# A change to a kernel

A Trainium2 kernel in raw Bass. Each change is traced through the code before it is run; then its result is given, and at the end why.

## The inputs

From the reference program:

~~~python
kernel_name = 'mk_dlrm_tower_d1_rec_r8_1a7abc'
~~~

The reference program's inputs, by name, type and shape:

~~~text
dense_ctx: float32 [512, 16]
ids: int32 [512, 39]
tbl_0: float32 [12500, 16]
tbl_1: float32 [12500, 16]
tbl_2: float32 [1250, 16]
tbl_3: float32 [1250, 16]
tbl_4: float32 [1000, 16]
tbl_5: float32 [1000, 16]
tbl_6: float32 [1250, 16]
tbl_7: float32 [125000, 16]
tbl_8: float32 [12500, 16]
tbl_9: float32 [1250, 16]
tbl_10: float32 [1250, 16]
tbl_11: float32 [1000, 16]
tbl_12: float32 [1250, 16]
tbl_13: float32 [1250, 16]
tbl_14: float32 [125000, 16]
tbl_15: float32 [1000, 16]
tbl_16: float32 [12500, 16]
tbl_17: float32 [1250, 16]
tbl_18: float32 [1250, 16]
tbl_19: float32 [125000, 16]
tbl_20: float32 [125000, 16]
tbl_21: float32 [1250, 16]
tbl_22: float32 [12500, 16]
tbl_23: float32 [12500, 16]
tbl_24: float32 [125000, 16]
tbl_25: float32 [12500, 16]
tbl_26: float32 [12500, 16]
tbl_27: float32 [12500, 16]
tbl_28: float32 [1250, 16]
tbl_29: float32 [125000, 16]
tbl_30: float32 [12500, 16]
tbl_31: float32 [125000, 16]
tbl_32: float32 [1000, 16]
tbl_33: float32 [1000, 16]
tbl_34: float32 [125000, 16]
tbl_35: float32 [1250, 16]
tbl_36: float32 [125000, 16]
tbl_37: float32 [125000, 16]
tbl_38: float32 [12500, 16]
W_top1: float32 [400, 512]
b_top1: float32 [512]
W_top2: float32 [512, 256]
b_top2: float32 [256]
W_top3: float32 [256, 1]
L0_rec_W0: float32 [128, 1521]
L0_rec_b0: float32 [128]
L0_rec_W1: float32 [128, 4992]
L0_rec_b1: float32 [128]
L0_rec_W2: float32 [128, 4992]
L0_rec_b2: float32 [128]
~~~

## The kernel

This version passes the check below.

~~~python
from contextlib import ExitStack
import numpy as np
import concourse.bass as bass
from concourse import mybir
F32 = mybir.dt.float32
F32R = mybir.dt.float32r
I32 = mybir.dt.int32
U32 = mybir.dt.uint32
ALU = mybir.AluOpType
ACT = mybir.ActivationFunctionType
AX = mybir.AxisListType
P = 128
B, F, D, H = 512, 39, 16, 128
FI, FO = 4, -(-F // 4)
FP = FI * FO
F1 = F + 1
CB = P // FI
COLS = CB * D
CHUNKS = B // CB
GB = P // D
GROUPS = CB // GB
R0 = F + 1
K0 = 3 * R0
T0 = (F // 2 + 1 + 2) // 3
COPIES = -(-(2 * R0 + F + 3 * T0) // F)
HID1, HID2, DENSE = 512, 256, 16
XT = 4
W1_PARTS = 3
C_FI, C_B, C_MASK = 0, FI, FI + CB
C_ID = C_MASK + GB
C_ALL = C_ID + P
JB = 4
OWNERS = "ADADAADADA"
BLOCKS = len(OWNERS)
HALF = BLOCKS // 2
NA, ND = OWNERS.count("A"), OWNERS.count("D")
NA0, ND0 = OWNERS[:HALF].count("A"), OWNERS[:HALF].count("D")
YA, YD = 3, 2
assert NA % YA == 0 and ND % YD == 0 and JB * BLOCKS >= F > JB * (BLOCKS - 1)
S_BIAS = JB * HALF
S_HALF = S_BIAS + 1
S_SUM = S_HALF + F - JB * HALF
SLOTS = S_SUM + 1
L0_TILES, L0_PRODS = 4, 2
L0_AFTER = ((0, 3), (0, 8), (1, 3), (1, 8), (2, 3), (2, 8), (3, 1))
LAY_AFTER, X0T_AFTER, G_AFTER = (0, 5), (1, 5), 6
DIAG_AFTER = {0: 0, 2: 1, 4: 2, 6: 3}
def fields_of(q):
    return range(JB * q, min(JB * q + JB, F))
def slot_of(q):
    return JB * q if q < HALF else S_HALF + JB * (q - HALF)
def uses_before(i, ring, x):
    if i >= ring:
        return T0 * x + i - ring + 1
    return 0 if isinstance(x, int) and x == 0 else T0 * (x - 1) + range(i, T0, ring)[-1] + 1
def wait_done(engine, semaphore, count):
    if not (isinstance(count, int) and count <= 0):
        engine.wait_ge(semaphore, count)
def build(nc, a):
    ctx = ExitStack()
    with ctx:
        def sb(name, shape, dt=F32):
            return ctx.enter_context(nc.sbuf_tensor(name, shape, dt))
        def ps(name, shape=(P, 512), dt=F32):
            return ctx.enter_context(nc.psum_tensor(name, list(shape), dt))
        def sem(name):
            return ctx.enter_context(nc.semaphore(name))
        const = sb("const", [P, C_ALL])
        rows = sb("rows", [P, CHUNKS, FO], I32)
        first_row = sb("first_row", [P, FO], I32)
        emb = sb("emb", [P, 2, FO * D])
        wide = sb("wide", [P, D, FP])
        x0 = sb("x0", [FP, COLS])
        x0t = sb("x0t", [P, XT, GROUPS * F1])
        w0 = sb("w0", [K0, T0, H])
        w1h = sb("w1h", [P, F * H], F32R)
        w1l = sb("w1l", [P, F * H], F32R)
        w2 = sb("w2", [P, F, H])
        x0a = sb("x0a", [K0, COLS])
        tiles = sb("tiles", [K0, L0_TILES, COLS])
        prod0 = sb("prod0", [K0, L0_PRODS, COLS])
        x1 = sb("x1", [P, COLS])
        x1h = sb("x1h", [P, COLS], F32R)
        x1l = sb("x1l", [P, COLS], F32R)
        prods = sb("prods", [P, SLOTS, H])
        x2t = sb("x2t", [P, GROUPS, H])
        diag = sb("diag", [P, 2, GB, F1])
        gram = sb("gram", [P, F1, B])
        z = sb("z", [P, 2, B])
        wt3 = sb("wt3", [P, HID2 // P])
        bias = sb("bias", [P, 2])
        bias2d = sb("bias2d", [P, 1])
        bt1 = sb("bt1", [P, HID1 // P])
        bt2 = sb("bt2", [P, HID2 // P])
        y = sb("y", [1, B])
        w0ab = gram[0:K0, 0:4, :].rearrange("p j b -> p (j b)")[:, 0:2 * T0 * H].rearrange("p (i n) -> p i n", i=2)
        after = prods[:, :, :].rearrange("p s h -> p (s h)")
        wt1 = after[:, 0:3 * HID1].rearrange("p (i n) -> p i n", i=3)
        wt2 = after[:, 3 * HID1:3 * HID1 + HID1 // P * HID2].rearrange("p (i n) -> p i n", i=HID1 // P)
        at = 3 * HID1 + HID1 // P * HID2
        wt1d, dense = after[0:DENSE, at:at + HID1], after[0:DENSE, at + HID1:at + HID1 + B]
        h1, h2 = gram[:, 0:4, :], gram[:, 4:6, :]
        scratch = nc.dram_tensor("x0_rows", (CHUNKS, COPIES * F, COLS), F32, kind="Internal").ap()
        acc0, misc, gps = ps("acc0"), ps("misc"), ps("gps")
        ya = [ps(f"ya{i}") for i in range(YA)]
        yd = [ps(f"yd{i}") for i in range(YD)]
        ids_in, const_in, w0_in, w1_in, w2_in = (sem(n) for n in ("ids_in", "const_in", "w0_in", "w1_in", "w2_in"))
        bias_in, mlp_in, out_done = sem("bias_in"), sem("mlp_in"), sem("out_done")
        gathered = [sem(f"gathered{i}") for i in range(2)]
        tile_in = [sem(f"tile_in{i}") for i in range(L0_TILES)]
        bias2d_ready = sem("bias2d_ready")
        w0_ready = sem("w0_ready")
        w1h_ready, w1_split = sem("w1h_ready"), sem("w1_split")
        rows_ready = sem("rows_ready")
        ones_ready = sem("ones_ready")
        wide_ready = sem("wide_ready")
        lay_done, x0_ready = sem("lay_done"), sem("x0_ready")
        scratch_in = sem("scratch_in")
        x0a_in = sem("x0a_in")
        prod0_ready, l0_done = sem("prod0_ready"), sem("l0_done")
        x1_ready = sem("x1_ready")
        x1h_front, x1h_back = sem("x1h_front"), sem("x1h_back")
        x1_front, x1_back = sem("x1_front"), sem("x1_back")
        z_sums = sem("z_sums")
        ya_ready, yd_ready = sem("ya_ready"), sem("yd_ready")
        ya_used, yd_used = sem("ya_used"), sem("yd_used")
        sums_done = sem("sums_done")
        x0t_done, x0t_ready = sem("x0t_done"), sem("x0t_ready")
        diag_ready = sem("diag_ready")
        g_done, g_ready = sem("g_done"), sem("g_ready")
        tail_mm, tail_act = sem("tail_mm"), sem("tail_act")
        FRONT, BACK = slice(0, (GROUPS - 1) * P), slice((GROUPS - 1) * P, COLS)
        def chunk_rows(c):
            return scratch[bass.ds(c, 1), :, :].rearrange("c r n -> (c r) n")
        def turned(c):
            return x0t[:, bass.ds(c & (XT - 1), 1), :].rearrange("p c n -> p (c n)")
        def w1_part(i):
            return slice(i * F // W1_PARTS * H, (i + 1) * F // W1_PARTS * H)
        hid, hid2 = (acc0, misc, gps, yd[1]), ya[0:2]
        block = ctx.enter_context(nc.Block())
        @block.sync
        def _(sp):
            def load_layer0(x):
                ready, free = 16 * (x + 1), T0 * x
                if not isinstance(x, int):
                    free = sp.to_reg(free)
                sp.wait_ge(scratch_in, ready)
                wait_done(sp, prod0_ready, free)
                for u in range(3):
                    sp.dma_start(x0a[u * R0:(u + 1) * R0, :], chunk_rows(x)[0:R0, :]).then_inc(x0a_in, 16)
                for i in range(T0):
                    wait_done(sp, prod0_ready, uses_before(i, L0_TILES, x))
                    sp.dma_start(tiles[:, i % L0_TILES, :],
                                 chunk_rows(x)[3 * i:3 * i + K0, :]).then_inc(tile_in[i % L0_TILES], 16)
            sp.dma_start(rows[:, :, :], a["ids"]).then_inc(ids_in, 16)
            sp.dma_start(first_row[:, :], a["first_row"]).then_inc(ids_in, 16)
            sp.dma_start(const[:, :], a["const"]).then_inc(const_in, 16)
            sp.dma_start(w0ab, a["w0ab"]).then_inc(w0_in, 16)
            for i, name in enumerate(("b0", "b2")):
                sp.dma_start(bias[:, i:i + 1], a[name].rearrange("(p o) -> p o", o=1)).then_inc(bias_in, 16)
            sp.dma_start(prods[:, S_BIAS, :], a["b1"].rearrange("(o h) -> o h", o=1).to_broadcast([P, H])
                         ).then_inc(bias_in, 16)
            sp.dma_start(w2[:, :, :], a["w1"]).then_inc(w1_in, 16)
            load_layer0(0)
            load_layer0(1)
            sp.wait_ge(w1_split, W1_PARTS)
            sp.dma_start(w2[:, :, :], a["w2"]).then_inc(w2_in, 16)
            with sp.Fori(2, CHUNKS) as x:
                load_layer0(x)
            sp.dma_start(wt3[:, :], a["w_top3"]).then_inc(mlp_in, 16)
            sp.dma_start(bt1[:, :], a["b_top1"]).then_inc(mlp_in, 16)
            sp.dma_start(bt2[:, :], a["b_top2"]).then_inc(mlp_in, 16)
            sp.wait_ge(sums_done, 2 * GROUPS * CHUNKS)
            sp.dma_start(wt1, a["W_top1"][0:3 * H, :].rearrange("(i p) n -> p i n", p=P)).then_inc(mlp_in, 16)
            sp.dma_start(wt1d, a["W_top1"][3 * H:, :]).then_inc(mlp_in, 16)
            sp.dma_start(dense, a["dense_t"]).then_inc(mlp_in, 16)
            sp.dma_start(wt2, a["W_top2"].rearrange("(i p) n -> p i n", p=P)).then_inc(mlp_in, 16)
            sp.wait_ge(tail_act, 8)
            sp.dma_start(a["out"].rearrange("b o -> o b"), y[:, :]).then_inc(out_done, 16)
            sp.wait_ge(out_done, 16)
        @block.gpsimd
        def _(pool):
            def gather(c, fo_range):
                for fo in fo_range:
                    pool.indirect_dma_start(
                        emb[:, c % 2, fo * D:(fo + 1) * D], None, a["tables"],
                        bass.IndirectOffsetOnAxis(ap=rows[:, c, fo:fo + 1].bitcast(U32), axis=0),
                    ).then_inc(gathered[c % 2], 16)
            def widen(c):
                pool.wait_ge(gathered[c % 2], 16 * FO * (c // 2 + 1))
                if c:
                    pool.wait_ge(lay_done, c)
                e = emb[:, c % 2, :].rearrange("p (f d o) -> p d f o", d=D, o=1).to_broadcast([P, D, FO, FI])
                mask = const[:, C_FI:C_FI + FI].rearrange("p (d f o) -> p d f o", d=1, f=1)
                pool.tensor_tensor(wide[:, :, :].rearrange("p d (f o) -> p d f o", o=FI), e,
                                   mask.to_broadcast([P, D, FO, FI]), ALU.mult).then_inc(wide_ready, 1)
            def multiply(x, i):
                if i == 0:
                    pool.wait_ge(x0a_in, 3 * 16 * (x + 1))
                slot = i % L0_TILES
                pool.wait_ge(tile_in[slot], 16 * (x * len(range(slot, T0, L0_TILES)) + i // L0_TILES + 1))
                wait_done(pool, l0_done, uses_before(i, L0_PRODS, x))
                pool.tensor_tensor(prod0[:, i % L0_PRODS, :], tiles[:, slot, :], x0a[:, :],
                                   ALU.mult).then_inc(prod0_ready, 1)
            def block_diagonal(c, g):
                n = GROUPS * c + g
                pool.wait_ge(x0t_ready, c + 1)
                wait_done(pool, g_done, n - 1)
                row = x0t[:, c % XT, g * F1:(g + 1) * F1].rearrange("p (o j) -> p o j", o=1)
                mask = const[:, C_MASK:C_MASK + GB].rearrange("p (b o) -> p b o", o=1)
                pool.tensor_tensor(diag[:, n % 2, :, :], row.to_broadcast([P, GB, F1]),
                                   mask.to_broadcast([P, GB, F1]), ALU.mult).then_inc(diag_ready, 1)
            pool.wait_ge(ids_in, 2 * 16)
            base = first_row[:, :].rearrange("p (o f) -> p o f", o=1).to_broadcast([P, CHUNKS, FO])
            pool.tensor_tensor(rows[:, :, :], rows[:, :, :], base, ALU.add).then_inc(rows_ready, 1)
            pool.wait_ge(rows_ready, 1)
            gather(0, range(FO))
            gather(1, range(FO))
            pool.memset(x0t[:, :, :].rearrange("p c (g j) -> p (c g) j", j=F1)[:, :, F:F1], 1.0).then_inc(ones_ready, 1)
            pool.wait_ge(const_in, 16)
            pool.wait_ge(ones_ready, 1)
            widen(0)
            widen(1)
            gather(2, range(FO))
            for i in range(T0):
                multiply(0, i)
            for c in range(CHUNKS):
                if c + 2 < CHUNKS:
                    widen(c + 2)
                for i in range(T0):
                    if c + 1 < CHUNKS:
                        multiply(c + 1, i)
                    if i in DIAG_AFTER:
                        block_diagonal(c, DIAG_AFTER[i])
                    if c + 3 < CHUNKS and 2 * i < FO:
                        gather(c + 3, range(2 * i, 2 * i + 2))
        @block.tensor
        def _(pe):
            def lay_out(c):
                pe.wait_ge(wide_ready, c + 1)
                for d in range(D):
                    mm = pe.matmul(misc[0:FP, d * CB:(d + 1) * CB], wide[:, d, :], const[:, C_B:C_B + CB],
                                   start=True, stop=True)
                mm.then_inc(lay_done, 1)
            def turn_x0(c):
                pe.wait_ge(x0_ready, c + 1)
                for g in range(GROUPS):
                    mm = pe.matmul(misc[:, g * F:(g + 1) * F], x0[0:F, g * P:(g + 1) * P],
                                   const[0:F, C_ID:C_ID + F], start=True, stop=True)
                mm.then_inc(x0t_done, 1)
            def layer0(x, i):
                pe.wait_ge(prod0_ready, T0 * x + i + 1)
                if i == 0:
                    wait_done(pe, x1_ready, x)
                pe.matmul(acc0[:, :], w0[:, i, :], prod0[:, i % L0_PRODS, :],
                          start=(i == 0), stop=(i == T0 - 1)).then_inc(l0_done, 1)
            def gram_group(n, g):
                pe.wait_ge(sums_done, 2 * n + 2)
                pe.wait_ge(diag_ready, n + 1)
                wait_done(pe, g_ready, n)
                pe.matmul(gps[:, 0:GB * F1], x2t[:, g, :],
                          diag[:, g % 2, :, :].rearrange("p b j -> p (b j)"),
                          start=True, stop=True).then_inc(g_done, 1)
            def layer1_block(n, g, q):
                k = OWNERS[:q].count(OWNERS[q])
                if OWNERS[q] == "A":
                    out, ready = ya[k % YA], ya_ready
                    wait_done(pe, ya_used, NA * n + k - YA + 1)
                else:
                    out, ready = yd[k % YD], yd_ready
                    wait_done(pe, yd_used, ND * n + k - YD + 1)
                fields = fields_of(q)
                cols = slice(fields[0] * H, (fields[-1] + 1) * H)
                xs, out = slice(g * P, (g + 1) * P), out[:, 0:len(fields) * H]
                pe.matmul(out, x1h[:, xs], w1h[:, cols], start=True, stop=False)
                pe.matmul(out, x1h[:, xs], w1l[:, cols], start=False, stop=False)
                pe.matmul(out, x1l[:, xs], w1h[:, cols], start=False, stop=True).then_inc(ready, 1)
            def chunk(c, prev, nxt, lay):
                for g in range(GROUPS):
                    if g == 0:
                        pe.wait_ge(x1_front, c + 1)
                    if g == GROUPS - 1:
                        pe.wait_ge(x1_back, c + 1)
                    for q in range(BLOCKS):
                        layer1_block(GROUPS * c + g, g, q)
                        if nxt and (g, q) in L0_AFTER:
                            layer0(c + 1, L0_AFTER.index((g, q)))
                        if lay and (g, q) == LAY_AFTER:
                            pe.wait_ge(x0t_ready, c + 2)
                            lay_out(c + 2)
                        if lay and (g, q) == X0T_AFTER:
                            turn_x0(c + 2)
                        if q == G_AFTER and (g or prev):
                            gram_group(GROUPS * c + g - 1, (g - 1) % GROUPS)
            pe.wait_ge(const_in, 16)
            lay_out(0)
            turn_x0(0)
            pe.wait_ge(x0t_ready, 1)
            lay_out(1)
            turn_x0(1)
            pe.wait_ge(w0_ready, 1)
            for i in range(T0):
                layer0(0, i)
            pe.wait_ge(w1_split, W1_PARTS)
            chunk(0, False, True, True)
            with pe.Fori(1, CHUNKS - 2) as c:
                chunk(c, True, True, True)
            chunk(CHUNKS - 2, True, True, False)
            chunk(CHUNKS - 1, True, False, False)
            gram_group(GROUPS * CHUNKS - 1, GROUPS - 1)
            l2 = yd[0]
            pe.wait_ge(w2_in, 16)
            pe.wait_ge(g_ready, GROUPS * CHUNKS)
            for j in range(F):
                mm = pe.matmul(l2[:, :], w2[:, j, :], gram[:, j, :], start=(j == 0), stop=(j == F - 1))
            mm.then_inc(tail_mm, 1)
            pe.wait_ge(mlp_in, 7 * 16)
            pe.wait_ge(z_sums, CHUNKS)
            for m, out in enumerate(hid):
                cols = slice(m * P, (m + 1) * P)
                pe.matmul(out[:, :], wt1[:, 0, cols], z[:, 0, :], start=True, stop=False)
                pe.matmul(out[:, :], wt1[:, 1, cols], gram[:, F, :], start=False, stop=False)
                pe.matmul(out[:, :], wt1d[:, cols], dense, start=False, stop=False)
            pe.wait_ge(tail_act, 1)
            for m, out in enumerate(hid):
                pe.matmul(out[:, :], wt1[:, 2, m * P:(m + 1) * P], z[:, 1, :],
                          start=False, stop=True).then_inc(tail_mm, 1)
            for i in range(HID1 // P):
                pe.wait_ge(tail_act, 2 + i)
                for m, out in enumerate(hid2):
                    mm = pe.matmul(out[:, :], wt2[:, i, m * P:(m + 1) * P], h1[:, i, :],
                                   start=(i == 0), stop=(i == HID1 // P - 1))
                    if i == HID1 // P - 1:
                        mm.then_inc(tail_mm, 1)
            for i in range(HID2 // P):
                pe.wait_ge(tail_act, 6 + i)
                mm = pe.matmul(l2[0:1, :], wt3[:, i:i + 1], h2[:, i, :],
                               start=(i == 0), stop=(i == HID2 // P - 1))
            mm.then_inc(tail_mm, 1)
        @block.vector
        def _(dve):
            def multiply(c, g, q):
                n, k, fields = GROUPS * c + g, OWNERS[:q].count("D"), fields_of(q)
                w, slot, at = len(fields), slot_of(q), g * F1 + fields[0]
                dve.wait_ge(yd_ready, ND * n + k + 1)
                if k in (0, ND0):
                    wait_done(dve, sums_done, 2 * n + (1 if k else 0) - 1)
                dve.tensor_tensor(prods[:, slot:slot + w, :],
                                  yd[k % YD][:, 0:w * H].rearrange("p (j h) -> p j h", h=H),
                                  turned(c)[:, at:at + w].rearrange("p (j o) -> p j o", o=1).to_broadcast([P, w, H]),
                                  ALU.mult).then_inc(yd_used, 1)
            def sum_half(c, g, half):
                n = GROUPS * c + g
                dve.wait_ge(ya_used, NA * n + (NA if half else NA0))
                dve.wait_ge(yd_used, ND * n + (ND if half else ND0))
                if half:
                    dve.wait_ge(sums_done, 2 * n + 1)
                    wait_done(dve, g_done, n - GROUPS + 1)
                    src, out = prods[:, S_HALF:SLOTS, :], x2t[:, g, :]
                else:
                    src, out = prods[:, 0:S_HALF, :], prods[:, S_SUM, :]
                dve.tensor_reduce(out, src.rearrange("p s h -> p h s"), AX.X, ALU.add).then_inc(sums_done, 1)
            def split_x1(c, cols, high, done):
                dve.wait_ge(high, c + 1)
                dve.tensor_tensor(x1l[:, cols], x1[:, cols], x1h[:, cols].bitcast(F32),
                                  ALU.subtract).then_inc(done, 1)
            def sum_dims(c):
                dve.tensor_reduce(z[:, 0, bass.ds(c * CB, CB)].rearrange("p (g b) -> p g b", g=GROUPS),
                                  x1[:, :].rearrange("p (g d b) -> p g b d", g=GROUPS, d=D), AX.X,
                                  ALU.add).then_inc(z_sums, 1)
            def chunk(c, prev, nxt):
                for g in range(GROUPS):
                    first = True
                    for half in range(2):
                        own = [q for q in range(half * HALF, (half + 1) * HALF) if OWNERS[q] == "D"]
                        for q in own:
                            multiply(c, g, q)
                            if q != own[0]:
                                continue
                            if half:
                                sum_half(c, g, 0)
                            elif g:
                                sum_half(c, g - 1, 1)
                            elif prev:
                                sum_half(c - 1, GROUPS - 1, 1)
                            if (g, half) == (0, 0):
                                split_x1(c, BACK, x1h_back, x1_back)
                            if (g, half) == (1, 0):
                                sum_dims(c)
                            if nxt and (g, half) == (GROUPS - 1, 1):
                                split_x1(c + 1, FRONT, x1h_front, x1_front)
            dve.wait_ge(w0_in, 16)
            dve.tensor_tensor(w0[:, :, :].rearrange("p s h -> p (s h)"), w0ab[:, 0], w0ab[:, 1],
                              ALU.add).then_inc(w0_ready, 1)
            w1 = w2[:, :, :].rearrange("p j h -> p (j h)")
            for i in range(W1_PARTS):
                dve.wait_ge(w1h_ready, i + 1)
                dve.tensor_tensor(w1l[:, w1_part(i)], w1[:, w1_part(i)], w1h[:, w1_part(i)].bitcast(F32),
                                  ALU.subtract).then_inc(w1_split, 1)
            dve.wait_ge(bias_in, 3 * 16)
            split_x1(0, FRONT, x1h_front, x1_front)
            chunk(0, False, True)
            with dve.Fori(1, CHUNKS - 1) as c:
                chunk(c, True, True)
            chunk(CHUNKS - 1, True, False)
            sum_half(CHUNKS - 1, GROUPS - 1, 1)
        @block.scalar
        def _(act):
            def evacuate_layout(c):
                act.wait_ge(lay_done, c + 1)
                wait_done(act, x0t_done, c)
                wait_done(act, scratch_in, 16 * c)
                act.activation(x0[:, :].rearrange("p (g d b) -> p g d b", g=GROUPS, d=D),
                               misc[0:FP, :].rearrange("p (d g b) -> p g d b", d=D, b=GB),
                               ACT.Copy).then_inc(x0_ready, 1)
                act.wait_ge(x0_ready, c + 1)
                act.dma_start(chunk_rows(c).rearrange("(u j) n -> j u n", u=COPIES),
                              x0[0:F, :].rearrange("p (u n) -> p u n", u=1).to_broadcast([F, COPIES, COLS]),
                              ).then_inc(scratch_in, 16)
            def evacuate_x0t(c):
                act.wait_ge(x0t_done, c + 1)
                act.activation(turned(c).rearrange("p (g j) -> p g j", j=F1)[:, :, 0:F],
                               misc[:, 0:GROUPS * F].rearrange("p (g j) -> p g j", j=F),
                               ACT.Copy).then_inc(x0t_ready, 1)
            def evacuate_x1(c):
                act.wait_ge(l0_done, T0 * (c + 1))
                wait_done(act, z_sums, c)
                act.activation(x1[:, :], acc0[:, :], ACT.Identity, bias=bias[:, 0:1]).then_inc(x1_ready, 1)
                act.wait_ge(x1_ready, c + 1)
                act.activation(x1h[:, FRONT], x1[:, FRONT], ACT.Copy).then_inc(x1h_front, 1)
            def split_back(c):
                wait_done(act, ya_ready, NA * GROUPS * c)
                act.activation(x1h[:, BACK], x1[:, BACK], ACT.Copy).then_inc(x1h_back, 1)
            def evacuate_gram(n):
                act.wait_ge(g_done, n + 1)
                act.activation(gram[:, :, bass.ds(n * GB, GB)],
                               gps[:, 0:GB * F1].rearrange("p (b j) -> p j b", b=GB),
                               ACT.Copy).then_inc(g_ready, 1)
            def multiply(c, g, q):
                n, k = GROUPS * c + g, OWNERS[:q].count("A")
                act.wait_ge(ya_ready, NA * n + k + 1)
                if k in (0, NA0):
                    wait_done(act, sums_done, 2 * n + (1 if k else 0) - 1)
                for i, j in enumerate(fields_of(q)):
                    mm = act.activation(prods[:, slot_of(q) + i, :], ya[k % YA][:, i * H:(i + 1) * H], ACT.Copy,
                                        scale=turned(c)[:, g * F1 + j:g * F1 + j + 1])
                mm.then_inc(ya_used, 1)
            def chunk(c, prev, nxt, lay):
                split_back(c)
                for g in range(GROUPS):
                    for q in range(BLOCKS):
                        if OWNERS[q] == "A":
                            multiply(c, g, q)
                        if lay and (g, q) == (LAY_AFTER[0], LAY_AFTER[1] + 2):
                            evacuate_layout(c + 2)
                        if lay and (g, q) == (X0T_AFTER[0], X0T_AFTER[1] + 2):
                            evacuate_x0t(c + 2)
                        if q == G_AFTER + 1 and (g or prev):
                            evacuate_gram(GROUPS * c + g - 1)
                        if nxt and (g, q) == (L0_AFTER[-1][0], L0_AFTER[-1][1] + 1):
                            evacuate_x1(c + 1)
            act.wait_ge(bias_in, 3 * 16)
            act.mul(bias2d[:, :], bias[:, 1:2], float(D)).then_inc(bias2d_ready, 1)
            evacuate_layout(0)
            evacuate_x0t(0)
            evacuate_layout(1)
            evacuate_x0t(1)
            act.wait_ge(w1_in, 16)
            w1 = w2[:, :, :].rearrange("p j h -> p (j h)")
            for i in range(W1_PARTS):
                act.activation(w1h[:, w1_part(i)], w1[:, w1_part(i)], ACT.Copy).then_inc(w1h_ready, 1)
            evacuate_x1(0)
            chunk(0, False, True, True)
            with act.Fori(1, CHUNKS - 2) as c:
                chunk(c, True, True, True)
            chunk(CHUNKS - 2, True, True, False)
            chunk(CHUNKS - 1, True, False, False)
            evacuate_gram(GROUPS * CHUNKS - 1)
            act.wait_ge(tail_mm, 1)
            act.wait_ge(bias2d_ready, 1)
            act.activation(z[:, 1, :], yd[0][:, :], ACT.Identity, bias=bias2d[:, 0:1]).then_inc(tail_act, 1)
            act.wait_ge(mlp_in, 7 * 16)
            for m, src in enumerate(hid):
                act.wait_ge(tail_mm, 2 + m)
                act.activation(h1[:, m, :], src[:, :], ACT.Relu, bias=bt1[:, m:m + 1]).then_inc(tail_act, 1)
            for m, src in enumerate(hid2):
                act.wait_ge(tail_mm, 6 + m)
                act.activation(h2[:, m, :], src[:, :], ACT.Relu, bias=bt2[:, m:m + 1]).then_inc(tail_act, 1)
            act.wait_ge(tail_mm, 8)
            act.activation(y[:, :], yd[0][0:1, :], ACT.Copy).then_inc(tail_act, 1)
def constants():
    pack = np.zeros((P, C_ALL), np.float32)
    for row in range(P):
        pack[row, C_FI + row // CB] = 1.0
        pack[row, C_B + row % CB] = 1.0
        pack[row, C_MASK + row % GB] = 1.0
        pack[row, C_ID + row] = 1.0
    return pack
def layer0_layout(w):
    w = w.reshape(H, F, F)
    pair = np.zeros((K0, 2, T0, H), np.float32)
    i = np.arange(F)
    for tile in range(T0):
        for u in range(3):
            shift = 3 * tile + u
            if shift > F // 2:
                continue
            pair[R0 * u:R0 * u + F, 0, tile] = w[:, i, (i + shift) % F].T
            if shift:
                pair[R0 * u:R0 * u + F, 1, tile] = w[:, (i + shift) % F, i].T
    return pair.reshape(K0, 2, T0 * H)
def kernel(**inputs):
    import concourse.bacc as bacc
    from concourse.bass_utils import run_bass_kernel_spmd
    def host(name):
        return np.ascontiguousarray(np.asarray(inputs[name]))
    tables = [host(f"tbl_{f}") for f in range(F)]
    starts = np.cumsum([0] + [len(t) for t in tables])
    field = np.minimum(np.arange(FP), F - 1).reshape(FO, FI)
    arrays = {
        "tables": np.concatenate(tables),
        "ids": host("ids").reshape(CHUNKS, CB, F)[:, :, field].transpose(3, 1, 0, 2).reshape(P, CHUNKS, FO),
        "first_row": np.repeat(starts[field.T].astype(np.int32), CB, axis=0),
        "const": constants(),
        "w0ab": layer0_layout(host("L0_rec_W0")),
        "w1": host("L0_rec_W1").reshape(H, F, H).transpose(2, 1, 0),
        "w2": host("L0_rec_W2").reshape(H, F, H).transpose(2, 1, 0),
        "b0": host("L0_rec_b0"), "b1": host("L0_rec_b1"), "b2": host("L0_rec_b2"),
        "W_top1": host("W_top1"), "W_top2": host("W_top2"),
        "dense_t": host("dense_ctx").T,
        "w_top3": host("W_top3").reshape(HID2 // P, P).T,
        "b_top1": host("b_top1").reshape(HID1 // P, P).T,
        "b_top2": host("b_top2").reshape(HID2 // P, P).T,
    }
    nc = bacc.Bacc("TRN2", target_bir_lowering=False, num_devices=1)
    aps = {}
    for name in arrays:
        arrays[name] = np.ascontiguousarray(arrays[name])
        aps[name] = nc.dram_tensor(f"in_{name}", arrays[name].shape, mybir.dt.from_np(arrays[name].dtype),
                                   kind="ExternalInput").ap()
    aps["out"] = nc.dram_tensor("out_y", (B, 1), F32, kind="ExternalOutput").ap()
    build(nc, aps)
    r = run_bass_kernel_spmd(nc, [{f"in_{n}": v for n, v in arrays.items()}], core_ids=[0])
    return r.results[0]["out_y"]
~~~

## The check

Each version is built for the chip and then run in the instruction-level simulator with its race detector on. The run must end, and the outputs must be finite and agree with the reference within bounds. A version can fail by a data race, a semaphore race, a deadlock, NaN or inf, wrong values, a read of memory that it has not written, or a refusal by the build. The simulator fills memory that was never written with NaN and refuses most reads of bytes that still belong to an earlier tile.

## Change 1, to the kernel above

~~~diff
--- before.py
+++ after.py
@@ -43,6 +43,7 @@
 SLOTS = S_SUM + 1
 L0_TILES, L0_PRODS = 4, 2
 L0_AFTER = ((0, 3), (0, 8), (1, 3), (1, 8), (2, 3), (2, 8), (3, 1))
+L0_AFTER_0 = ((1, 3), (1, 6), (1, 9), (2, 2), (2, 5), (2, 8), (3, 1))
 LAY_AFTER, X0T_AFTER, G_AFTER = (0, 5), (1, 5), 6
 DIAG_AFTER = {0: 0, 2: 1, 4: 2, 6: 3}
 def fields_of(q):
@@ -136,6 +137,14 @@
             return x0t[:, bass.ds(c & (XT - 1), 1), :].rearrange("p c n -> p (c n)")
         def w1_part(i):
             return slice(i * F // W1_PARTS * H, (i + 1) * F // W1_PARTS * H)
+        def multiply0(engine, x, i):
+            if i == 0:
+                engine.wait_ge(x0a_in, 3 * 16 * (x + 1))
+            slot = i % L0_TILES
+            engine.wait_ge(tile_in[slot], 16 * (x * len(range(slot, T0, L0_TILES)) + i // L0_TILES + 1))
+            wait_done(engine, l0_done, uses_before(i, L0_PRODS, x))
+            engine.tensor_tensor(prod0[:, i % L0_PRODS, :], tiles[:, slot, :], x0a[:, :],
+                                 ALU.mult).then_inc(prod0_ready, 1)
         hid, hid2 = (acc0, misc, gps, yd[1]), ya[0:2]
         block = ctx.enter_context(nc.Block())
         @block.sync
@@ -181,6 +190,7 @@
         @block.gpsimd
         def _(pool):
             def gather(c, fo_range):
+                wait_done(pool, wide_ready, c - 1)
                 for fo in fo_range:
                     pool.indirect_dma_start(
                         emb[:, c % 2, fo * D:(fo + 1) * D], None, a["tables"],
@@ -194,14 +204,6 @@
                 mask = const[:, C_FI:C_FI + FI].rearrange("p (d f o) -> p d f o", d=1, f=1)
                 pool.tensor_tensor(wide[:, :, :].rearrange("p d (f o) -> p d f o", o=FI), e,
                                    mask.to_broadcast([P, D, FO, FI]), ALU.mult).then_inc(wide_ready, 1)
-            def multiply(x, i):
-                if i == 0:
-                    pool.wait_ge(x0a_in, 3 * 16 * (x + 1))
-                slot = i % L0_TILES
-                pool.wait_ge(tile_in[slot], 16 * (x * len(range(slot, T0, L0_TILES)) + i // L0_TILES + 1))
-                wait_done(pool, l0_done, uses_before(i, L0_PRODS, x))
-                pool.tensor_tensor(prod0[:, i % L0_PRODS, :], tiles[:, slot, :], x0a[:, :],
-                                   ALU.mult).then_inc(prod0_ready, 1)
             def block_diagonal(c, g):
                 n = GROUPS * c + g
                 pool.wait_ge(x0t_ready, c + 1)
@@ -215,21 +217,21 @@
             pool.tensor_tensor(rows[:, :, :], rows[:, :, :], base, ALU.add).then_inc(rows_ready, 1)
             pool.wait_ge(rows_ready, 1)
             gather(0, range(FO))
-            gather(1, range(FO))
+            gather(1, range(3))
             pool.memset(x0t[:, :, :].rearrange("p c (g j) -> p (c g) j", j=F1)[:, :, F:F1], 1.0).then_inc(ones_ready, 1)
             pool.wait_ge(const_in, 16)
             pool.wait_ge(ones_ready, 1)
             widen(0)
+            gather(1, range(3, FO))
+            gather(2, range(2))
             widen(1)
-            gather(2, range(FO))
-            for i in range(T0):
-                multiply(0, i)
+            gather(2, range(2, FO))
             for c in range(CHUNKS):
                 if c + 2 < CHUNKS:
                     widen(c + 2)
                 for i in range(T0):
                     if c + 1 < CHUNKS:
-                        multiply(c + 1, i)
+                        multiply0(pool, c + 1, i)
                     if i in DIAG_AFTER:
                         block_diagonal(c, DIAG_AFTER[i])
                     if c + 3 < CHUNKS and 2 * i < FO:
@@ -276,6 +278,7 @@
                 pe.matmul(out, x1h[:, xs], w1l[:, cols], start=False, stop=False)
                 pe.matmul(out, x1l[:, xs], w1h[:, cols], start=False, stop=True).then_inc(ready, 1)
             def chunk(c, prev, nxt, lay):
+                l0_after = L0_AFTER if prev else L0_AFTER_0
                 for g in range(GROUPS):
                     if g == 0:
                         pe.wait_ge(x1_front, c + 1)
@@ -283,8 +286,8 @@
                         pe.wait_ge(x1_back, c + 1)
                     for q in range(BLOCKS):
                         layer1_block(GROUPS * c + g, g, q)
-                        if nxt and (g, q) in L0_AFTER:
-                            layer0(c + 1, L0_AFTER.index((g, q)))
+                        if nxt and (g, q) in l0_after:
+                            layer0(c + 1, l0_after.index((g, q)))
                         if lay and (g, q) == LAY_AFTER:
                             pe.wait_ge(x0t_ready, c + 2)
                             lay_out(c + 2)
@@ -295,12 +298,12 @@
             pe.wait_ge(const_in, 16)
             lay_out(0)
             turn_x0(0)
+            pe.wait_ge(w0_ready, 1)
+            for i in range(T0):
+                layer0(0, i)
             pe.wait_ge(x0t_ready, 1)
             lay_out(1)
             turn_x0(1)
-            pe.wait_ge(w0_ready, 1)
-            for i in range(T0):
-                layer0(0, i)
             pe.wait_ge(w1_split, W1_PARTS)
             chunk(0, False, True, True)
             with pe.Fori(1, CHUNKS - 2) as c:
@@ -377,21 +380,23 @@
                             multiply(c, g, q)
                             if q != own[0]:
                                 continue
+                            if nxt and (g, half) == (GROUPS - 1, 1):
+                                split_x1(c + 1, FRONT, x1h_front, x1_front)
+                            if (g, half) == (0, 0):
+                                split_x1(c, BACK, x1h_back, x1_back)
                             if half:
                                 sum_half(c, g, 0)
                             elif g:
                                 sum_half(c, g - 1, 1)
                             elif prev:
                                 sum_half(c - 1, GROUPS - 1, 1)
-                            if (g, half) == (0, 0):
-                                split_x1(c, BACK, x1h_back, x1_back)
                             if (g, half) == (1, 0):
                                 sum_dims(c)
-                            if nxt and (g, half) == (GROUPS - 1, 1):
-                                split_x1(c + 1, FRONT, x1h_front, x1_front)
             dve.wait_ge(w0_in, 16)
             dve.tensor_tensor(w0[:, :, :].rearrange("p s h -> p (s h)"), w0ab[:, 0], w0ab[:, 1],
                               ALU.add).then_inc(w0_ready, 1)
+            for i in range(T0):
+                multiply0(dve, 0, i)
             w1 = w2[:, :, :].rearrange("p j h -> p (j h)")
             for i in range(W1_PARTS):
                 dve.wait_ge(w1h_ready, i + 1)
@@ -457,19 +462,19 @@
                             evacuate_x0t(c + 2)
                         if q == G_AFTER + 1 and (g or prev):
                             evacuate_gram(GROUPS * c + g - 1)
-                        if nxt and (g, q) == (L0_AFTER[-1][0], L0_AFTER[-1][1] + 1):
+                        if nxt and (g, q) == (L0_AFTER[-1][0], L0_AFTER[-1][1] - 1):
                             evacuate_x1(c + 1)
             act.wait_ge(bias_in, 3 * 16)
             act.mul(bias2d[:, :], bias[:, 1:2], float(D)).then_inc(bias2d_ready, 1)
             evacuate_layout(0)
             evacuate_x0t(0)
-            evacuate_layout(1)
-            evacuate_x0t(1)
             act.wait_ge(w1_in, 16)
             w1 = w2[:, :, :].rearrange("p j h -> p (j h)")
             for i in range(W1_PARTS):
                 act.activation(w1h[:, w1_part(i)], w1[:, w1_part(i)], ACT.Copy).then_inc(w1h_ready, 1)
             evacuate_x1(0)
+            evacuate_layout(1)
+            evacuate_x0t(1)
             chunk(0, False, True, True)
             with act.Fori(1, CHUNKS - 2) as c:
                 chunk(c, True, True, True)
~~~

### Trace

1. The hunks, in order.
- `L0_AFTER_0`: new PE positions for `layer0(1, i)` in chunk 0.
- `multiply0`: the body of the old Pool `multiply` with an engine argument; touches `tiles`, `x0a`, `prod0`, `x0a_in`, `tile_in`, `l0_done`, `prod0_ready`.
- `gather` gains `wait_done(pool, wide_ready, c - 1)`; touches `emb`, `gathered`.
- Pool `multiply` is removed; its three waits reappear in `multiply0`.
- Pool prologue: the gathers of chunks 1 and 2 are split around `widen(0)` and `widen(1)`; the chunk 0 products leave Pool.
- PE `chunk` picks `l0_after`.
- PE prologue: `layer0(0, i)` moves ahead of `lay_out(1)`; banks `acc0`, `misc`.
- DVE `chunk`: both `split_x1` calls move ahead of `sum_half`.
- DVE prologue: `multiply0(dve, 0, i)` for all i.
- ACT `chunk`: `evacuate_x1(c + 1)` moves from (3, 2) to (3, 0); touches `x1`, `x1h`, `acc0`.
- ACT prologue: `evacuate_layout(1)` and `evacuate_x0t(1)` move after `evacuate_x1(0)`.

2. Constants: FO = 10, CB = 32, CHUNKS = 16, GROUPS = 4, T0 = 22 // 3 = 7, K0 = 120. `OWNERS` gives A at q = 0, 2, 3, 5, 6, 8, 9 wait-checked against the string "ADADAADADA": positions 0 A, 1 D, 2 A, 3 D, 4 A, 5 A, 6 D, 7 A, 8 D, 9 A. The string governs, so the first list is replaced: A at 0, 2, 4, 5, 7, 9 and D at 1, 3, 6, 8. NA = 6, ND = 4, which satisfies the assert on YA = 3 and YD = 2.

3. Gathers. Does chunk 2 overwrite `emb[:, 0]` under `widen(0)`? `gather(2, range(2))` waits `wide_ready >= 1`, the increment attached to `widen(0)`, so the read has completed. Can `gathered[0] >= 160` be met by chunk 2 increments? Chunk 2 is issued only after that wait, so it cannot. `gathered[1]` receives 3 + 7 DMAs, 160 in all, before `widen(1)`; chunk 3 waits `wide_ready >= 2`. `widen(2)` waits 320, reached by 2 + 8 more DMAs. At c = 12, `gather(15)` waits 14 and `widen(14)` has been issued, bringing 15. The counts hold.

4. Prologue order for chunk 0. ACT `evacuate_layout(0)` writes scratch, SP loads `x0a` and tiles 0..3, and tile 4 waits `prod0_ready >= 1`. DVE needs `w0_in`, then product 0. Product 2 waits `l0_done >= 1`. PE issues `layer0(0, i)` after `turn_x0(0)` and `w0_ready`, both reachable. DVE then takes `w1h_ready`, given by ACT after `evacuate_x0t(0)` and `w1_in`. `evacuate_x1(0)` waits `l0_done >= 7`, met by PE before `lay_out(1)`. `lay_out(1)` waits `x0t_ready >= 1` and `wide_ready >= 2`; `widen(1)` waits `lay_done >= 1`. `evacuate_layout(1)` follows, then `turn_x0(1)`. No cycle forms in the prologue. The DVE operands are SBUF fp32 of 120 partitions, both inputs starting at partition 0, so the quadrant hang condition is not met.

5. `prod0_ready` now has two producers. Could Pool's increments mix with DVE's first seven? Pool `multiply0(pool, 1, 0)` waits `x0a_in >= 96`, and SP issues those three DMAs only after `prod0_ready >= 7` in `load_layer0(1)`. All DVE increments therefore precede the first Pool one. Slot 0 of `prod0` is protected by `uses_before(0, 2, 1)` = 0 + 6 + 1 = 7 on `l0_done`.

6. `w1_split` and SP: `load_layer0(1)` precedes `sp.wait_ge(w1_split, 3)`. It needs Pool products up to i = 2 (tile 6 waits `prod0_ready >= 10`), and product 2 needs `l0_done >= 8`, that is `layer0(1, 0)` at (1, 3) of chunk 0. `w2` is needed only in the tail, so the delay blocks nothing. Pool's `block_diagonal(0, 0)` follows product 0, and PE needs it at (1, 6); `block_diagonal(0, 1)` follows product 2 and is needed at (2, 6), after `l0_done` 8. `block_diagonal(0, 2)` waits `g_done >= 1`, given at (1, 6). The last entry of `L0_AFTER_0` is again (3, 1).

7. The ACT move. ACT's loop is `if OWNERS[q] == "A": multiply(c, g, q)` and then `if nxt and (g, q) == (3, 0): evacuate_x1(c + 1)`. For c = 0 ACT at (3, 0) first waits `ya_ready >= 6*3 + 0 + 1 = 19`, runs the block, and then waits `l0_done >= 14`. Does PE reach the fourteenth `layer0` without more from ACT? PE issues block (3, 0), block (3, 1), then `layer0(1, 6)`. Block (3, 1) is a D block with k = 0 and waits `yd_used >= 4*3 + 0 - 2 + 1 = 11`, DVE's multiply at (2, 6), which lies before anything that depends on ACT's (3, 0). `layer0(1, 6)` waits `prod0_ready >= 14`; Pool's product 6 waits `l0_done >= 12` and comes after `block_diagonal(0, 2)`, all met by (2, 8). So `l0_done` reaches 14 and no cycle closes. `z_sums >= 1` comes from `sum_dims(0)` at DVE (1, 1), earlier still. At c = 14 the wait is 112 and has the same shape.

8. What `evacuate_x1(c + 1)` overwrites. It writes all of `x1`, then `x1h[:, FRONT]`. Readers of `x1` in chunk c: `split_x1` FRONT and BACK and `sum_dims` on DVE, `split_back` and the `x1h[:, FRONT]` copy of `evacuate_x1(c)` on ACT. Is the BACK split done? `l0_done >= 14` follows PE's `pe.wait_ge(x1_back, c + 1)` at g = 3, and matmuls complete in program order by the Trainium skill's page "TensorE: Matmul & The Clock Gate", so the BACK split, and through `x1h_back` also `split_back`, have completed. The FRONT split is behind `x1_front`. Readers of `x1h[:, FRONT]` are the FRONT split and the matmuls of g = 0..2; the matmuls precede `layer0(c + 1, 6)` on PE. The earlier position is still covered by `l0_done`.

9. DVE order. At (3, half 1), after multiply q = 6, `split_x1(c + 1, FRONT)` waits `x1h_front >= c + 2`, which ACT gives at (3, 0), before its block q = 5 that PE block 6 does not need beyond ring waits. It writes `x1l[:, FRONT]`, read by g = 0..2 matmuls, all done before `yd_ready` of (3, 6). At (0, half 0), `split_x1(c, BACK)` waits `x1h_back >= c + 1` ahead of `sum_half(c - 1, 3, 1)`. ACT gives it in `split_back(c)` at the head of its chunk, after `ya_ready >= 24c`. Block (3, 9) is A and is PE's last reader of BACK in chunk c - 1, so both `x1h` and `x1l` BACK writes are ordered. ACT's last multiply of chunk c - 1 needs `sums_done >= 2n` only, given earlier. The neighbours on DVE touch `prods` and `x2t`, not `x1l`.

10. `misc` and `x0` in the prologue. `lay_out(1)` writes `misc` after `x0t_ready >= 1`. `evacuate_layout(1)` waits `x0t_done >= 1` and `scratch_in >= 16` before writing `x0`. `turn_x0(1)` waits `x0_ready >= 2`. ACT reads `acc0` while PE writes `misc`, a different bank. `layer0(1, 0)` waits `x1_ready >= 1` before reusing `acc0`. PE's (0, 5) wait on `x0t_ready >= 2` is met in ACT's prologue.

11. Weighing. No cycle, miscount or unordered pair was found, and no space grows. The riskiest new access is the earlier `evacuate_x1(c + 1)` write of `x1` and `x1h[:, FRONT]`, closed by `act.wait_ge(l0_done, T0 * (c + 1))`; next is the shared `prod0_ready`, closed by SP's wait on it before the `x0a` loads. The version is expected to pass.

Verdict before the run: it passes the check (chance of passing: 82 in 100).

### Result

The version passed the check.

## Why change 1 passed

A near version failed with a data race:

~~~text
RaceCondition: Single-core race (core 0)
WRITE(emb) without proper synchronization with prior op READ(emb) which is Pool instruction #21, but this WRITE is only synchronized with Pool instructions through #20. The current op is SDMA packets on SWDGE queue 0 (qPoolDynamic) engines 0,1,2,3,4,5,6,7,8,9,10,11,12,13,14,15 (#20 on engine 0).
Prior Instruction I-232 :  PL TensorTensor wait:S[gathered0]>=160 out=[dt.float32@wide_set:[[640, 128], [1, 640]]] in=[dt.float32@emb_set:[[320, 128], [1, 16], [16, 10], [0, 4]], dt.float32@const_set:[[172, 128], [0, 16], [0, 10], [1, 4]]] op=AluOpType.mult  update:S[wide_ready]++1
[cut]
~~~

From that version to this one:

~~~diff
--- before.py
+++ after.py
@@ -191,4 +191,5 @@
         def _(pool):
             def gather(c, fo_range):
+                wait_done(pool, wide_ready, c - 1)
                 for fo in fo_range:
                     pool.indirect_dma_start(
~~~

The exposed spot is `gather(2, range(2))`, moved ahead of `widen(1)`. It writes `emb[:, 0]`, which `widen(0)` reads. The rule comes from the message: a DMA write must be synchronized with the completion of an earlier Pool read, and Pool queue order does not give that.

In the earlier kernel `gather(2, range(FO))` followed `widen(1)`, whose `pool.wait_ge(lay_done, c)` implied `lay_out(0)`, which waits `wide_ready >= 1`. The new position loses that chain. `wait_done(pool, wide_ready, c - 1)` replaces it: for c = 2 it waits for 1, the increment attached to `widen(0)`.

The near version lacks only that line. Its prior instruction I-232 waits `gathered0>=160`, reads `emb` and increments `wide_ready`, so it is `widen(0)`, Pool #21, and the write is synchronized only through #20. The message does not name the writer; by the code, the only writes to `emb[:, 0]` issued between `widen(0)` and the `lay_done` wait of `widen(1)` are the two DMAs of `gather(2, range(2))`, and the first has 10 + 3 + 7 = 20 gathers before it.

The loop's `gather(c + 3, ...)` stays covered by `widen(c + 2)` waiting `lay_done >= c + 2`. The Trainium skill's page "DMA: Bandwidth & Descriptors" says DMA engines do not wait on semaphores, so the wait must precede the issue. Behaviour on a chip: not run.

The trace in hindsight. The forecast was right. Step 3 decided it by closing the `emb[:, 0]` overwrite with `wide_ready >= 1`.

Step 2 first gives A at "0, 2, 3, 5, 6, 8, 9"; the true list, 0, 2, 4, 5, 7, 9, follows in the same step.

Step 9 says ACT's last multiply "needs `sums_done >= 2n` only". That block, q = 9 with k = 5, waits `ya_ready >= 6n + 6` and has no `sums_done` wait; the 2n wait stands at q = 5, where k = NA0 = 3.

Step 11 left the moved gather out of its ranking, though the near version failed there. The run settles, in the simulator, that the moved `evacuate_x1` and the shared `prod0_ready` raise no race or deadlock.

To carry over. When a Pool gather into a double-buffered slot moves ahead of an instruction whose wait implied that the slot's last reader had finished, check that a wait or an explicit drain on Pool ahead of the gather still implies that this reader has finished before the gather is issued.
